# A change to a kernel

A Trainium2 kernel in Tile for eight cores. Each change is traced through the code before it is run; then its result is given, and at the end why.

## The inputs

From the reference program:

~~~python
kernel_name = 'mk_seq_postln_d1_jaxref_r4_962933'
~~~

The reference program's inputs, by name, type and shape, before any split over the cores:

~~~text
L0_attn_x: bfloat16 [1, 4096, 256]
L0_attn_Wqkv: bfloat16 [256, 768]
L0_attn_bqkv: bfloat16 [768]
L0_attn_gamma_q: bfloat16 [256]
L0_attn_beta_q: bfloat16 [256]
L0_attn_gamma_k: bfloat16 [256]
L0_attn_beta_k: bfloat16 [256]
L0_attn_Wo: bfloat16 [256, 256]
L0_attn_bo: bfloat16 [256]
L0_ffn_sg_w: bfloat16 [512, 256]
L0_ffn_su_w: bfloat16 [512, 256]
L0_ffn_sd_w: bfloat16 [256, 512]
L0_ffn_router_w: bfloat16 [8, 256]
L0_ffn_routing_bias: bfloat16 [8]
L0_ffn_wg: bfloat16 [8, 512, 256]
L0_ffn_wu: bfloat16 [8, 512, 256]
L0_ffn_wd: bfloat16 [8, 256, 512]
~~~

## The kernel

This version passes the check below.

~~~python
import ml_dtypes
import numpy as np
import concourse.bass as bass
import concourse.tile as tile
from concourse import mybir
from concourse.dve_ops import TENSOR_MUL_SAT
BF = mybir.dt.bfloat16
F32 = mybir.dt.float32
ACTF = mybir.ActivationFunctionType
OP = mybir.AluOpType
RANKS = ("core_a", "core_b", "hbm")
P = 128
NT = 4
H = 16
D = 16
G = D + 1
WSH = 384
WEX = 3072
def input_shard_spec():
    return {
        "L0_attn_x": (None, RANKS, None),
        "L0_ffn_sg_w": (RANKS, None),
        "L0_ffn_su_w": (RANKS, None),
        "L0_ffn_sd_w": (RANKS, None),
        "L0_ffn_wg": (RANKS, None, None),
        "L0_ffn_wu": (RANKS, None, None),
        "L0_ffn_wd": (RANKS, None, None),
    }
def _const_table():
    p = np.arange(P)[:, None]
    m = np.arange(P)[None, :]
    cols = {}
    cols["ident"] = (p == m)
    cols["causal"] = (p <= m)
    cols["strict"] = (p < m)
    cols["ones"] = np.ones((P, P))
    cols["fold"] = (p % 16 == m % 16)
    cols["row0"] = (p == 0) & (m >= 0)
    cols["block"] = np.repeat((p // 16 == np.arange(8)[None, :])[:, :, None], G, 2).reshape(P, 8 * G)
    offs, parts, at = {}, [], 0
    for k, v in cols.items():
        offs[k] = (at, v.shape[1])
        at += v.shape[1]
        parts.append(np.asarray(v, np.float32))
    return np.concatenate(parts, 1).astype(ml_dtypes.bfloat16), offs
def _rank_table():
    r = np.arange(8)[:, None, None]
    p = np.arange(P)[None, :, None]
    m = np.arange(P)[None, None, :]
    return ((p % 16 == m % 16) & (p // 16 < r)).astype(ml_dtypes.bfloat16).reshape(8 * P, P)
def kernel(tc: tile.TileContext, ins: dict, outs: list) -> None:
    nc = tc.nc
    out = outs[0]
    x = ins["L0_attn_x"]
    pid = nc.partition_id()
    tab, offs = _const_table()
    ctab = nc.inline_tensor(tab, name="ctab")
    rtab = nc.inline_tensor(_rank_table(), name="rtab")
    par = np.stack([(np.arange(P) // 16) % 2 == 0, (np.arange(P) // 16) % 2 == 1], 1).astype(np.float32)
    ptab = nc.inline_tensor(par, name="ptab")
    p = np.arange(P)[:, None]
    FH = mybir.dt.float16
    i8 = nc.inline_tensor(
        np.concatenate(
            [
                np.arange(8)[None, :] + 0 * p,
                512 * np.arange(8)[None, :] + 0 * p,
                p // 16 == np.arange(8)[None, :],
                2 * (np.arange(NT)[None, :] * P + p),
            ],
            1,
        ).astype(np.float32),
        name="i8",
    )
    io = nc.inline_tensor(
        np.concatenate([np.arange(P)[None, :] % 16 + 0 * p, np.arange(256)[None, :] + 0 * p], 1).astype(np.float16),
        name="io",
    )
    V, S, T, GP = nc.vector, nc.scalar, nc.tensor, nc.gpsimd
    import contextlib
    with contextlib.ExitStack() as st:
        cst = st.enter_context(tc.sbuf_pool(name="cst", bufs=1))
        wk = st.enter_context(tc.sbuf_pool(name="wk", bufs=2))
        psA = st.enter_context(tc.psum_pool(name="psA", bufs=4))
        psB = st.enter_context(tc.psum_pool(name="psB", bufs=4))
        def ct(shape, dt, name):
            return cst.tile(shape, dt, name=name)
        xs = ct([P, NT, 256], BF, "xs")
        wqkv = ct([P, 2, 768], BF, "wqkv")
        C = ct([P, tab.shape[1]], BF, "C")
        nc.sync.dma_start(out=xs[:], in_=x[0].rearrange("(b p) c -> p b c", p=P))
        nc.scalar.dma_start(out=C[:], in_=ctab[:, :])
        nc.sync.dma_start(out=wqkv[:], in_=ins["L0_attn_Wqkv"][:, :].rearrange("(h p) n -> p h n", p=P))
        pq = ct([P, 2], F32, "parq")
        nc.scalar.dma_start(out=pq[:], in_=ptab[:, :])
        bq = ct([P, 768], BF, "bq")
        V.memset(bq[:], 0.0)
        nc.scalar.dma_start(out=bq[0:1, :], in_=ins["L0_attn_bqkv"][:].unsqueeze(0))
        gq = ct([P, 4, 2], BF, "gq")
        for i, n in enumerate(["gamma_q", "beta_q"]):
            nc.scalar.dma_start(
                out=gq[:, i, :],
                in_=ins["L0_attn_" + n][:].rearrange("(h p) -> p h", p=P),
                allow_slow_non_contiguous=True,
            )
        gk = ct([P, 2, 256], BF, "gk")
        for i, n in enumerate(["gamma_k", "beta_k"]):
            nc.scalar.dma_start(out=gk[:, i, :], in_=ins["L0_attn_" + n][:].partition_broadcast(P))
        wgn = ct([P, 4, 256], BF, "wgn")
        wun = ct([P, 4, 256], BF, "wun")
        wdn = ct([P, 2, 512], BF, "wdn")
        nc.sync.dma_start(out=wgn[:], in_=ins["L0_ffn_wg"][0].rearrange("(b p) c -> p b c", p=P))
        nc.sync.dma_start(out=wun[:], in_=ins["L0_ffn_wu"][0].rearrange("(b p) c -> p b c", p=P))
        nc.sync.dma_start(out=wdn[:], in_=ins["L0_ffn_wd"][0].rearrange("(b p) c -> p b c", p=P))
        sgu = ct([P, 256], BF, "sgu")
        nc.sync.dma_start(out=sgu[0:64, :], in_=ins["L0_ffn_sg_w"][:, :])
        nc.sync.dma_start(out=sgu[64:128, :], in_=ins["L0_ffn_su_w"][:, :])
        sdn = ct([32, 512], BF, "sdn")
        nc.sync.dma_start(out=sdn[:], in_=ins["L0_ffn_sd_w"][:, :])
        wo = ct([P, 2, 256], BF, "wo")
        nc.sync.dma_start(out=wo[:], in_=ins["L0_attn_Wo"][:, :].rearrange("(h p) n -> p h n", p=P))
        bo = ct([P, 256], BF, "bo")
        V.memset(bo[:], 0.0)
        nc.sync.dma_start(out=bo[0:1, :], in_=ins["L0_attn_bo"][:].unsqueeze(0))
        rwn = ct([8, 256], BF, "rwn")
        nc.sync.dma_start(out=rwn[:], in_=ins["L0_ffn_router_w"][:, :])
        rbb = ct([P, 8], BF, "rbb")
        nc.sync.dma_start(out=rbb[:], in_=ins["L0_ffn_routing_bias"][:].partition_broadcast(P))
        rm = ct([P, P], BF, "rm")
        nc.sync.dma_start(out=rm[:], in_=rtab[bass.ds(pid * P, P), :])
        i8s = ct([P, 28], F32, "i8s")
        nc.sync.dma_start(out=i8s[:], in_=i8[:, :])
        iota8, e512, blk8, tok = i8s[:, 0:8], i8s[:, 8:16], i8s[:, 16:24], i8s[:, 24:28]
        ios = ct([P, 384], FH, "ios")
        nc.sync.dma_start(out=ios[:], in_=io[:, :])
        iom, ioc = ios[:, 0:P], ios[:, P:384]
        def cc_(k):
            a, n = offs[k]
            return C[:, a : a + n]
        ident = cc_("ident")
        s16 = ct([16, 2 * 8 * G], BF, "s16")
        sall = ct([P, 2 * 8 * G], BF, "sall")
        wmine = ct([P, WEX + WSH], BF, "wmine")
        wall = ct([P, 8, WEX + WSH], BF, "wall")
        ymine = ct([P, NT, 256], BF, "ymine")
        yall = ct([P, 8, NT, 256], BF, "yall")
        cc = st.enter_context(
            tc.collective(
                replica_groups=[list(range(8))],
                shared_outs=[sall[:], wall[:], yall[:]],
                sems=3,
            )
        )
        sem_s, sem_w, sem_y = cc.sems
        yT = ct([P, 4096, 2], BF, "yT")
        GP.memset(yT[:], 0.0)
        xT = ct([P, 2, 512], BF, "xT")
        for hf in range(2):
            tp = psB.tile([P, 512], BF, name="tp", tag="b")
            for tb in range(NT):
                T.transpose(tp[:, tb * P : (tb + 1) * P], xs[:, tb, hf * P : (hf + 1) * P], ident)
            if hf == 0:
                V.tensor_copy(xT[:, hf, :], tp[:])
            else:
                S.copy(xT[:, hf, :], tp[:])
        vaug = ct([P, NT, H, G], BF, "vaug")
        V.memset(vaug[:], 1.0)
        qn = ct([P, NT, 256], BF, "qn")
        kn = ct([P, NT, 256], BF, "kn")
        for tb in range(NT):
            ts = slice(tb * P, (tb + 1) * P)
            qk = psA.tile([P, 512], F32, name="qk", tag="a")
            T.matmul(qk[:], cc_("row0"), bq[:, 0:512], start=True, stop=False)
            T.matmul(qk[:], xT[:, 0, ts], wqkv[:, 0, 0:512], start=False, stop=False)
            T.matmul(qk[:], xT[:, 1, ts], wqkv[:, 1, 0:512], start=False, stop=True)
            vp = psB.tile([P, 256], F32, name="vp", tag="b")
            T.matmul(vp[:], cc_("row0"), bq[:, 512:768], start=True, stop=False)
            T.matmul(vp[:], xT[:, 0, ts], wqkv[:, 0, 512:768], start=False, stop=False)
            T.matmul(vp[:], xT[:, 1, ts], wqkv[:, 1, 512:768], start=False, stop=True)
            S.copy(vaug[:, tb, :, 0:D], vp[:].rearrange("p (h g) -> p h g", h=H))
            bs = wk.tile([P, 2, 6], F32, name="bs")
            mv = wk.tile([P, 2, 2], F32, name="mv")
            for i in range(2):
                V.bn_stats(bs[:, i, :], qk[:, i * 256 : (i + 1) * 256])
                V.bn_aggr(mv[:, i, :], bs[:, i, :])
            rs = wk.tile([P, 2], F32, name="rs")
            S.activation(rs[:], mv[:, :, 1], ACTF.Sqrt, scale=256.0 / 255.0)
            V.tensor_scalar(rs[:], rs[:], 1e-6, None, OP.add)
            V.reciprocal(rs[:], rs[:])
            nm = wk.tile([P, 2], F32, name="nm")
            V.scalar_tensor_tensor(nm[:], mv[:, :, 0], -1.0, rs[:], OP.mult, OP.mult)
            S.activation(qn[:, tb, :], qk[:, 0:256], ACTF.Identity, bias=nm[:, 0:1], scale=rs[:, 0:1])
            V.tensor_scalar(kn[:, tb, :], qk[:, 256:512], mv[:, 1, 0:1], rs[:, 1:2], OP.subtract, OP.mult)
            V.tensor_tensor(kn[:, tb, :], kn[:, tb, :], gk[:, 0, :], OP.mult)
            V.tensor_tensor(kn[:, tb, :], kn[:, tb, :], gk[:, 1, :], OP.add)
            V.tensor_tensor(kn[:, tb, :], kn[:, tb, :], kn[:, tb, :], OP.mult)
        kvl = ct([P, NT, 2, 8 * G], BF, "kvl")
        kvp = [psA.tile([P, 8 * G], F32, name="kvp", tag="a") for _ in range(2)]
        for tb in range(NT):
            for hf in range(2):
                T.matmul(
                    kvp[hf][:],
                    kn[:, tb, hf * P : (hf + 1) * P],
                    vaug[:, tb, hf * 8 : hf * 8 + 8, :],
                    start=tb == 0,
                    stop=tb == NT - 1,
                    skip_group_check=True,
                )
                V.tensor_tensor(kvl[:, tb, hf, :], kvp[hf][:], cc_("block"), OP.mult)
        sp = psB.tile([P, 2 * 8 * G], F32, name="sp", tag="b")
        T.matmul(sp[:], cc_("fold"), kvl[:, NT - 1, :, :], start=True, stop=True)
        V.tensor_copy(s16[:], sp[0:16, :])
        inc = cc.remote_dma_broadcast_einops(sall[:], s16[:], remote_sem=sem_s, repeat="R f c -> S (R f) c")
        cc.wait_inc(sem_s, inc, acquire=[sall[:]])
        pieces = []
        for src, base in ((wgn, 0), (wun, 1024)):
            for hf in range(2):
                pieces.append((base + hf * 512, [(src[:, b, hf * P : (hf + 1) * P]) for b in range(4)]))
        for bb in range(2):
            pieces.append((2048 + bb * 512, [wdn[:, j, (2 * bb + i) * P : (2 * bb + i + 1) * P] for i in range(2) for j in range(2)]))
        pieces.append((WEX, [sgu[:, 0:P], sgu[:, P:256]]))
        for n, (base, srcs) in enumerate(pieces):
            tp = psB.tile([P, 512], BF, name="wtp", tag="b")
            for i, s in enumerate(srcs):
                T.transpose(tp[:, i * P : (i + 1) * P], s, ident)
            w = len(srcs) * P
            if n % 2 == 0:
                V.tensor_copy(wmine[:, base : base + w], tp[:, 0:w])
            else:
                S.copy(wmine[:, base : base + w], tp[:, 0:w])
        tp = psB.tile([P, 128], BF, name="wtp2", tag="b")
        for b in range(4):
            T.transpose(tp[:, b * 32 : (b + 1) * 32], sdn[:, b * P : (b + 1) * P], ident[0:32, 0:32])
        V.tensor_copy(wmine[:, WEX + 256 : WEX + 384], tp[:])
        inc = cc.remote_dma_broadcast_einops(wall[:], wmine[:], remote_sem=sem_w, repeat="R p f -> S p R f")
        cc.wait_inc(sem_w, inc, acquire=[wall[:]])
        ab = ct([P, 2, 2, 2], F32, "ab")
        for pr in range(2):
            for i in range(2):
                V.tensor_scalar(ab[:, pr, i, :], gq[:, i, :], pq[:, pr : pr + 1], None, OP.mult)
        qT = ct([P, 2, 2, 512], BF, "qT")
        kT = ct([P, 2, 512], BF, "kT")
        for hf in range(2):
            tp = psB.tile([P, 512], BF, name="tp", tag="b")
            for tb in range(NT):
                T.transpose(tp[:, tb * P : (tb + 1) * P], qn[:, tb, hf * P : (hf + 1) * P], ident)
            for pr in range(2):
                S.activation(
                    qT[:, pr, hf, :], tp[:], ACTF.Square, bias=ab[:, pr, 1, hf : hf + 1], scale=ab[:, pr, 0, hf : hf + 1]
                )
            tp = psB.tile([P, 512], BF, name="tp", tag="b")
            for tb in range(NT):
                T.transpose(tp[:, tb * P : (tb + 1) * P], kn[:, tb, hf * P : (hf + 1) * P], ident)
            V.tensor_copy(kT[:, hf, :], tp[:])
        ops = []
        causal4 = cc_("causal").unsqueeze(1).to_broadcast([P, 4, P])
        for tb in range(NT):
            ts = slice(tb * P, (tb + 1) * P)
            pT = wk.tile([P, H, P], BF, name="pT")
            for j in range(4):
                sc = psA.tile([P, 4, P], F32, name="sc", tag="a")
                rows = slice(32 * j, 32 * j + 32)
                for n in range(4):
                    hf, pr = n // 2, n % 2
                    T.matmul(sc[:, n, :], kT[rows, hf, ts], qT[rows, pr, hf, ts], start=True, stop=True)
                V.tensor_tensor(pT[:, 4 * j : 4 * j + 4, :], sc[:], causal4, OP.mult)
            o = psB.tile([P, H, G], F32, name="o", tag="b")
            ops.append(o)
            for n in range(H):
                j, hf, pr = n // 4, (n % 4) // 2, n % 2
                h = hf * 8 + 2 * j + pr
                T.matmul(o[:, h, :], pT[:, n, :], vaug[:, tb, h, :], start=n == 0, stop=False, skip_group_check=True)
            if tb > 0:
                for hf in range(2):
                    for pr in range(2):
                        T.matmul(
                            o[:, hf * 8 : hf * 8 + 8, :],
                            qT[:, pr, hf, ts],
                            kvl[:, tb - 1, hf, :],
                            start=False,
                            stop=False,
                            skip_group_check=True,
                        )
        rp = psA.tile([P, 2 * 8 * G], F32, name="rp", tag="a")
        T.matmul(rp[:], rm[:], sall[:], start=True, stop=True)
        kvr = ct([P, 2, 8 * G], BF, "kvr")
        for hf in range(2):
            V.tensor_tensor(kvr[:, hf, :], rp[:, hf * 8 * G : (hf + 1) * 8 * G], cc_("block"), OP.mult)
        tp = psB.tile([P, 16], BF, name="rtp", tag="b")
        for hf in range(2):
            T.transpose(tp[:, hf * 8 : hf * 8 + 8], rwn[:, hf * P : (hf + 1) * P], ident[0:8, 0:8])
        rwT = ct([P, 2, 8], BF, "rwT")
        V.tensor_copy(rwT[:], tp[:].rearrange("p (h e) -> p h e", h=2))
        eps = ct([P, 1], F32, "eps")
        V.memset(eps[:], 1e-5)
        x1 = ct([P, NT, 256], F32, "x1")
        hi = ct([P, 512, 2], BF, "hi")
        lo = ct([P, 2, 512], BF, "lo")
        def layernorm(dst, r, eng):
            bs = wk.tile([P, 6], F32, name="lbs")
            mv = wk.tile([P, 2], F32, name="lmv")
            V.bn_stats(bs[:], r)
            V.bn_aggr(mv[:], bs[:])
            rs = wk.tile([P, 1], F32, name="lrs")
            S.activation(rs[:], mv[:, 1:2], ACTF.Sqrt, bias=eps[:])
            V.reciprocal(rs[:], rs[:])
            V.tensor_scalar(dst, r, mv[:, 0:1], rs[:], OP.subtract, OP.mult)
        for tb in range(NT):
            ts = slice(tb * P, (tb + 1) * P)
            o = ops[tb]
            for hf in range(2):
                for pr in range(2):
                    T.matmul(
                        o[:, hf * 8 : hf * 8 + 8, :],
                        qT[:, pr, hf, ts],
                        kvr[:, hf, :],
                        start=False,
                        stop=hf == 1 and pr == 1,
                        skip_group_check=True,
                    )
            z = wk.tile([P, H], F32, name="z")
            V.tensor_scalar(z[:], o[:, :, D], 1e-6, None, OP.add)
            V.reciprocal(z[:], z[:])
            at = wk.tile([P, H, D], BF, name="at")
            V.tensor_tensor(at[:], o[:, :, 0:D], z[:].unsqueeze(2).to_broadcast([P, H, D]), OP.mult)
            tp = psA.tile([P, 256], BF, name="atp", tag="a")
            for hf in range(2):
                T.transpose(tp[:, hf * P : (hf + 1) * P], at[:, hf * 8 : hf * 8 + 8, :], ident)
            aT = wk.tile([P, 2, P], BF, name="aT")
            S.copy(aT[:], tp[:].rearrange("p (h t) -> p h t", h=2))
            pr_ = psA.tile([P, 256], F32, name="prj", tag="a")
            T.matmul(pr_[:], cc_("row0"), bo[:], start=True, stop=False)
            T.matmul(pr_[:], aT[:, 0, :], wo[:, 0, :], start=False, stop=False)
            T.matmul(pr_[:], aT[:, 1, :], wo[:, 1, :], start=False, stop=True)
            r = wk.tile([P, 256], F32, name="r")
            V.tensor_tensor(r[:], pr_[:], xs[:, tb, :], OP.add)
            layernorm(x1[:, tb, :], r[:], V)
            xh = wk.tile([P, 256], BF, name="xh")
            S.copy(xh[:], x1[:, tb, :])
            xl = wk.tile([P, 256], BF, name="xl")
            V.tensor_tensor(xl[:], x1[:, tb, :], xh[:], OP.subtract)
            for src, dst in ((xh, hi[:, ts, :].rearrange("p t h -> p h t")), (xl, lo[:, :, ts])):
                tp = psA.tile([P, 256], BF, name="xtp", tag="a")
                for hf in range(2):
                    T.transpose(tp[:, hf * P : (hf + 1) * P], src[:, hf * P : (hf + 1) * P], ident)
                S.copy(dst, tp[:].rearrange("p (h t) -> p h t", h=2))
        lg = psB.tile([P, NT, 8], F32, name="lg", tag="b")
        for tb in range(NT):
            ts = slice(tb * P, (tb + 1) * P)
            for n, (s, hf) in enumerate([(0, 0), (0, 1), (1, 0), (1, 1)]):
                lhs = hi[:, ts, hf] if s == 0 else lo[:, hf, ts]
                T.matmul(lg[:, tb, :], lhs, rwT[:, hf, :], start=n == 0, stop=n == 3)
        pb = ct([P, NT, 8], F32, "pb")
        V.tensor_tensor(pb[:], lg[:], rbb[:].unsqueeze(1).to_broadcast([P, NT, 8]), OP.add)
        S.activation(pb[:], pb[:], ACTF.Sigmoid)
        mx = ct([P, NT, 8], F32, "mx")
        mi = ct([P, NT, 8], mybir.dt.uint32, "mi")
        for tb in range(NT):
            V.max(mx[:, tb, :], pb[:, tb, :])
            V.max_index(mi[:, tb, :], mx[:, tb, :], pb[:, tb, :])
        mif = ct([P, 2, NT], F32, "mif")
        V.tensor_copy(mif[:], mi[:, :, 0:2].rearrange("p b c -> p c b"))
        oh = ct([P, 2, NT, 8], BF, "oh")
        V.tensor_tensor(
            oh[:],
            iota8.unsqueeze(1).unsqueeze(1).to_broadcast([P, 2, NT, 8]),
            mif[:].unsqueeze(3).to_broadcast([P, 2, NT, 8]),
            OP.is_equal,
        )
        ohs = ct([P, NT, 8], BF, "ohs")
        V.tensor_tensor(ohs[:], oh[:, 0], oh[:, 1], OP.add)
        rk = psB.tile([P, NT + 1, 8], F32, name="rk", tag="b")
        T.matmul(rk[:, 0:NT, :], cc_("strict"), ohs[:], start=True, stop=False, skip_group_check=True)
        for tb in range(NT):
            T.matmul(
                rk[:, tb + 1 :, :],
                cc_("ones"),
                ohs[:, tb, :].unsqueeze(1).to_broadcast([P, NT - tb, 8]),
                start=False,
                stop=tb == NT - 1,
                skip_group_check=True,
            )
        cnt = ct([1, 8], mybir.dt.int32, "cnt")
        V.tensor_scalar(cnt[:], rk[0:1, NT, :], 1.0, None, OP.max)
        R2 = ct([P, NT, 8], F32, "R2")
        V.tensor_tensor(R2[:], rk[:, 0:NT, :], e512.unsqueeze(1).to_broadcast([P, NT, 8]), OP.add)
        pt = ct([P, 2, NT, 8], F32, "pt")
        V.tensor_tensor(pt[:], oh[:], R2[:].unsqueeze(1).to_broadcast([P, 2, NT, 8]), OP.mult)
        pos = ct([P, 8], F32, "pos")
        V.tensor_reduce(pos[:], pt[:], axis=mybir.AxisListType.X, op=OP.add)
        fi = ct([P, 8], mybir.dt.int32, "fi")
        V.tensor_scalar(fi[:], pos[:], 1.0 / 16.0, -0.46875, OP.mult, OP.add)
        fl = ct([P, 8], F32, "fl")
        V.tensor_copy(fl[:], fi[:])
        md = ct([P, 8], F32, "md")
        V.scalar_tensor_tensor(md[:], fl[:], -16.0, pos[:], OP.mult, OP.add)
        FH = mybir.dt.float16
        A = ct([P, 8, P], FH, "A")
        B = ct([P, 8, 256], FH, "B")
        for i in range(8):
            GP.tensor_scalar(A[:, i, :], iom, md[:, i : i + 1], None, OP.is_equal)
            V.tensor_scalar(B[:, i, :], ioc, fl[:, i : i + 1], tok[:, i % NT : i % NT + 1], OP.is_equal, OP.mult)
        ip = psB.tile([P, 256], F32, name="ip", tag="b")
        for i in range(8):
            T.matmul(ip[:], A[:, i, :], B[:, i, :], start=i == 0, stop=i == 7)
        idx = ct([P, 256], mybir.dt.uint16, "idx")
        V.tensor_copy(idx[:], ip[:])
        dd = ct([P, 2, 8, 8], BF, "dd")
        m32 = ct([P, 2, 8], F32, "m32")
        V.tensor_scalar(m32[:, 0, :], fl[:], 32.0, None, OP.mult)
        V.tensor_scalar(m32[:, 1, :], md[:], 2.0, None, OP.mult)
        V.tensor_tensor(
            dd[:],
            blk8.unsqueeze(1).unsqueeze(1).to_broadcast([P, 2, 8, 8]),
            m32[:].unsqueeze(3).to_broadcast([P, 2, 8, 8]),
            OP.mult,
        )
        cp = psB.tile([P, 64], F32, name="cp", tag="b")
        for i in range(2):
            T.matmul(cp[:], cc_("fold"), dd[:, i], start=i == 0, stop=i == 1)
        cidx = ct([P, 64], mybir.dt.uint16, "cidx")
        V.tensor_copy(cidx[:], cp[:])
        sm = ct([P, NT], F32, "sm")
        V.tensor_tensor(sm[:], mx[:, :, 0], mx[:, :, 1], OP.add)
        V.reciprocal(sm[:], sm[:])
        w2 = ct([P, 2, NT], F32, "w2")
        V.tensor_tensor(
            w2[:], mx[:, :, 0:2].rearrange("p b c -> p c b"), sm[:].unsqueeze(1).to_broadcast([P, 2, NT]), OP.mult
        )
        dg = ct([P, 2, NT, P], BF, "dg")
        wB = ct([P, 2, 512, 2], BF, "wB")
        for c in range(2):
            for tb in range(NT):
                V.tensor_scalar(dg[:, c, tb, :], ident, w2[:, c, tb : tb + 1], None, OP.mult)
            wp = psB.tile([P, 512], F32, name="wp", tag="b")
            T.matmul(wp[:], cc_("ones"), dg[:, c], start=True, stop=True)
            S.copy(wB[:, c], wp[:].unsqueeze(2).to_broadcast([P, 512, 2]))
        regs = {}
        for eng, k in ((T, "pe"), (S, "act"), (V, "dve")):
            for e in range(8):
                n = eng.value_load(cnt[0:1, e : e + 1], min_val=1, max_val=512)
                r1, r2 = eng.shape_register(2 * e), eng.shape_register(2 * e + 1)
                eng.move_shape([r1, r2], [[(1, n)], [(2, n)]])
                regs[k, e] = (r1, r2)
        wsg = ct([P, 2, 2, 8, 64], BF, "wsg")
        for hf in range(2):
            for which in range(2):
                a = WEX + hf * P + which * 64
                V.tensor_copy(wsg[:, which, hf], wall[:, :, a : a + 64])
        racc = [psB.tile([P, 2, 256], F32, name="racc", tag="b") for _ in range(2)]
        hT = wk.tile([P, 4, 512], BF, name="hTs")
        for b in range(4):
            gu = []
            for which in range(2):
                ps = psA.tile([P, 512], F32, name="gu", tag="a")
                gu.append(ps)
                for hf in range(2):
                    T.matmul(ps[:], wsg[:, which, hf, 2 * b : 2 * b + 2, :], hi[:, :, hf], start=hf == 0, stop=hf == 1)
            sl = wk.tile([P, 512], BF, name="sl")
            S.activation(sl[:], gu[0][:], ACTF.Silu)
            V.tensor_tensor(hT[:, b, :], gu[1][:], sl[:], OP.mult)
        for tb in range(NT):
            ts = slice(tb * P, (tb + 1) * P)
            for b in range(4):
                rhs = wall[:, :, WEX + 256 + b * 32 : WEX + 288 + b * 32]
                T.matmul(
                    racc[tb // 2][:, tb % 2, :], hT[:, b, ts], rhs,
                    start=b == 0 and tb % 2 == 0, stop=False, skip_group_check=True,
                )
        for e in range(8):
            xe = wk.tile([P, 512, 2], BF, name="xe")
            GP.indirect_copy(xe[:], hi[:], idx[:, e * 32 : e * 32 + 32], True)
            p1, p2 = regs["pe", e]
            a1, a2 = regs["act", e]
            v1, v2 = regs["dve", e]
            hT = wk.tile([P, 4, 512], BF, name="hT")
            for b in range(4):
                gu = []
                for which in range(2):
                    ps = psA.tile([P, 512], F32, name="gu", tag="a")
                    gu.append(ps)
                    for hf in range(2):
                        a = which * 1024 + hf * 512 + b * P
                        T.matmul(
                            ps[:].shape_from_register(p1),
                            wall[:, e, a : a + P],
                            xe[:, :, hf].shape_from_register(p2),
                            start=hf == 0,
                            stop=hf == 1,
                        )
                sl = wk.tile([P, 512], BF, name="sl")
                S.activation(sl[:].shape_from_register(a1), gu[0][:].shape_from_register(a1), ACTF.Silu)
                V.custom_op(
                    TENSOR_MUL_SAT,
                    out=hT[:, b, :].shape_from_register(v1),
                    in0=gu[1][:].shape_from_register(v1),
                    in1=sl[:].shape_from_register(v1),
                    s0=3.3895e38,
                    s1=-3.3895e38,
                )
            for hf in range(2):
                y = psB.tile([P, 512], F32, name="y", tag="b")
                for b in range(4):
                    a = 2048 + b * 256 + hf * P
                    T.matmul(
                        y[:].shape_from_register(p1),
                        wall[:, e, a : a + P],
                        hT[:, b, :].shape_from_register(p1),
                        start=b == 0,
                        stop=b == 3,
                    )
                dst = yT[:, e * 512 : (e + 1) * 512, hf]
                if hf == 0:
                    S.activation(dst.shape_from_register(a2), y[:].shape_from_register(a1), ACTF.Copy)
                else:
                    V.tensor_copy(dst.shape_from_register(v2), y[:].shape_from_register(v1))
        for c in range(2):
            yg = wk.tile([P, 512, 2], BF, name="yg")
            GP.indirect_copy(yg[:], yT[:], cidx[:, c * 32 : c * 32 + 32], True)
            V.tensor_tensor(yg[:], yg[:], wB[:, c], OP.mult)
            for tb in range(NT):
                ts = slice(tb * P, (tb + 1) * P)
                for hf in range(2):
                    T.matmul(
                        racc[tb // 2][:, tb % 2, hf * P : (hf + 1) * P], yg[:, ts, hf], ident,
                        start=False, stop=c == 1 and hf == 1, skip_group_check=True,
                    )
        for tb in range(NT):
            V.tensor_tensor(x1[:, tb, :], racc[tb // 2][:, tb % 2, :], x1[:, tb, :], OP.add)
        for tb in range(NT):
            layernorm(ymine[:, tb, :], x1[:, tb, :], V)
        inc = cc.remote_dma_broadcast_einops(yall[:], ymine[:], remote_sem=sem_y, repeat="R p b c -> S p R b c")
        cc.wait_inc(sem_y, inc, acquire=[yall[:]])
        nc.sync.dma_start(out=out[0].rearrange("(r b p) c -> p r b c", r=8, p=P), in_=yall[:])
~~~

## The check

Each version is built for the chip and then run in the instruction-level simulator with its race detector on. The run must end, and the outputs must be finite and agree with the reference within bounds. A version can fail by a data race, a semaphore race, a deadlock, NaN or inf, wrong values, a read of memory that it has not written, or a refusal by the build. The simulator fills memory that was never written with NaN and refuses most reads of bytes that still belong to an earlier tile. Tile gives a tile its slot at its first write; tiles of one tag take their slots in the order in which the code first writes them, while other ready work may be reordered; a deadlock over slots is found when the kernel is built.

## Change 1, to the kernel above

~~~diff
--- before.py
+++ after.py
@@ -66,20 +66,21 @@
                 np.arange(8)[None, :] + 0 * p,
                 512 * np.arange(8)[None, :] + 0 * p,
                 p // 16 == np.arange(8)[None, :],
-                2 * (np.arange(NT)[None, :] * P + p),
+                np.arange(NT)[None, :] * P + p,
             ],
             1,
         ).astype(np.float32),
         name="i8",
     )
     io = nc.inline_tensor(
-        np.concatenate([np.arange(P)[None, :] % 16 + 0 * p, np.arange(256)[None, :] + 0 * p], 1).astype(np.float16),
+        np.concatenate([np.arange(P)[None, :] % 16 + 0 * p, np.arange(256)[None, :] + 0 * p, p % 16 == np.arange(P)[None, :] % 16], 1).astype(np.float16),
         name="io",
     )
     V, S, T, GP = nc.vector, nc.scalar, nc.tensor, nc.gpsimd
     import contextlib
     with contextlib.ExitStack() as st:
         cst = st.enter_context(tc.sbuf_pool(name="cst", bufs=1))
+        xep = st.enter_context(tc.sbuf_pool(name="xep", bufs=8))
         wk = st.enter_context(tc.sbuf_pool(name="wk", bufs=2))
         psA = st.enter_context(tc.psum_pool(name="psA", bufs=4))
         psB = st.enter_context(tc.psum_pool(name="psB", bufs=4))
@@ -131,9 +132,9 @@
         i8s = ct([P, 28], F32, "i8s")
         nc.sync.dma_start(out=i8s[:], in_=i8[:, :])
         iota8, e512, blk8, tok = i8s[:, 0:8], i8s[:, 8:16], i8s[:, 16:24], i8s[:, 24:28]
-        ios = ct([P, 384], FH, "ios")
+        ios = ct([P, 512], FH, "ios")
         nc.sync.dma_start(out=ios[:], in_=io[:, :])
-        iom, ioc = ios[:, 0:P], ios[:, P:384]
+        iom, ioc, ifold = ios[:, 0:P], ios[:, P:384], ios[:, 384:512]
         def cc_(k):
             a, n = offs[k]
             return C[:, a : a + n]
@@ -152,7 +153,7 @@
             )
         )
         sem_s, sem_w, sem_y = cc.sems
-        yT = ct([P, 4096, 2], BF, "yT")
+        yT = ct([P, 1536, 2], BF, "yT")
         GP.memset(yT[:], 0.0)
         xT = ct([P, 2, 512], BF, "xT")
         for hf in range(2):
@@ -369,19 +370,31 @@
         )
         ohs = ct([P, NT, 8], BF, "ohs")
         V.tensor_tensor(ohs[:], oh[:, 0], oh[:, 1], OP.add)
-        rk = psB.tile([P, NT + 1, 8], F32, name="rk", tag="b")
+        ogt = ct([P, 2, NT, 8], BF, "ogt")
+        V.tensor_tensor(
+            ogt[:],
+            iota8.unsqueeze(1).unsqueeze(1).to_broadcast([P, 2, NT, 8]),
+            mif[:].unsqueeze(3).to_broadcast([P, 2, NT, 8]),
+            OP.is_gt,
+        )
+        rk = psB.tile([P, NT + 2, 8], F32, name="rk", tag="b")
         T.matmul(rk[:, 0:NT, :], cc_("strict"), ohs[:], start=True, stop=False, skip_group_check=True)
         for tb in range(NT):
             T.matmul(
-                rk[:, tb + 1 :, :],
+                rk[:, tb + 1 : NT + 1, :],
                 cc_("ones"),
                 ohs[:, tb, :].unsqueeze(1).to_broadcast([P, NT - tb, 8]),
                 start=False,
-                stop=tb == NT - 1,
+                stop=False,
                 skip_group_check=True,
             )
-        cnt = ct([1, 8], mybir.dt.int32, "cnt")
-        V.tensor_scalar(cnt[:], rk[0:1, NT, :], 1.0, None, OP.max)
+        for i in range(8):
+            T.matmul(
+                rk[:, NT + 1, :], cc_("ones"), ogt[:, i // NT, i % NT, :], start=False, stop=i == 7, skip_group_check=True
+            )
+        cnt = ct([1, 16], mybir.dt.int32, "cnt")
+        V.tensor_scalar(cnt[:, 0:8], rk[0:1, NT, :], 1.0, None, OP.max)
+        V.tensor_copy(cnt[:, 8:16], rk[0:1, NT + 1, :])
         R2 = ct([P, NT, 8], F32, "R2")
         V.tensor_tensor(R2[:], rk[:, 0:NT, :], e512.unsqueeze(1).to_broadcast([P, NT, 8]), OP.add)
         pt = ct([P, 2, NT, 8], F32, "pt")
@@ -398,28 +411,30 @@
         A = ct([P, 8, P], FH, "A")
         B = ct([P, 8, 256], FH, "B")
         for i in range(8):
-            GP.tensor_scalar(A[:, i, :], iom, md[:, i : i + 1], None, OP.is_equal)
+            V.tensor_scalar(A[:, i, :], iom, md[:, i : i + 1], None, OP.is_equal)
             V.tensor_scalar(B[:, i, :], ioc, fl[:, i : i + 1], tok[:, i % NT : i % NT + 1], OP.is_equal, OP.mult)
         ip = psB.tile([P, 256], F32, name="ip", tag="b")
         for i in range(8):
             T.matmul(ip[:], A[:, i, :], B[:, i, :], start=i == 0, stop=i == 7)
-        idx = ct([P, 256], mybir.dt.uint16, "idx")
-        V.tensor_copy(idx[:], ip[:])
-        dd = ct([P, 2, 8, 8], BF, "dd")
-        m32 = ct([P, 2, 8], F32, "m32")
-        V.tensor_scalar(m32[:, 0, :], fl[:], 32.0, None, OP.mult)
-        V.tensor_scalar(m32[:, 1, :], md[:], 2.0, None, OP.mult)
+        idx = ct([P, 257], mybir.dt.uint16, "idx")
+        V.memset(idx[:], 0)
+        V.tensor_copy(idx[:, 0:256], ip[:])
+        off = ct([P, 8], F32, "off")
+        V.tensor_copy(off[:], rk[:, NT + 1, :])
+        R3 = ct([P, NT, 8], F32, "R3")
+        V.tensor_tensor(R3[:], rk[:, 0:NT, :], off[:].unsqueeze(1).to_broadcast([P, NT, 8]), OP.add)
+        V.tensor_tensor(pt[:], oh[:], R3[:].unsqueeze(1).to_broadcast([P, 2, NT, 8]), OP.mult)
+        pc = ct([P, 8], F32, "pc")
+        V.tensor_reduce(pc[:], pt[:], axis=mybir.AxisListType.X, op=OP.add)
+        dd = ct([P, 8, 8], FH, "dd")
         V.tensor_tensor(
-            dd[:],
-            blk8.unsqueeze(1).unsqueeze(1).to_broadcast([P, 2, 8, 8]),
-            m32[:].unsqueeze(3).to_broadcast([P, 2, 8, 8]),
-            OP.mult,
+            dd[:], blk8.unsqueeze(1).to_broadcast([P, 8, 8]), pc[:].unsqueeze(2).to_broadcast([P, 8, 8]), OP.mult
         )
         cp = psB.tile([P, 64], F32, name="cp", tag="b")
-        for i in range(2):
-            T.matmul(cp[:], cc_("fold"), dd[:, i], start=i == 0, stop=i == 1)
-        cidx = ct([P, 64], mybir.dt.uint16, "cidx")
-        V.tensor_copy(cidx[:], cp[:])
+        T.matmul(cp[:], ifold, dd[:], start=True, stop=True)
+        cidx = ct([P, 65], mybir.dt.uint16, "cidx")
+        V.memset(cidx[:], 0)
+        V.tensor_copy(cidx[:, 0:64], cp[:])
         sm = ct([P, NT], F32, "sm")
         V.tensor_tensor(sm[:], mx[:, :, 0], mx[:, :, 1], OP.add)
         V.reciprocal(sm[:], sm[:])
@@ -435,13 +450,16 @@
             wp = psB.tile([P, 512], F32, name="wp", tag="b")
             T.matmul(wp[:], cc_("ones"), dg[:, c], start=True, stop=True)
             S.copy(wB[:, c], wp[:].unsqueeze(2).to_broadcast([P, 512, 2]))
-        regs = {}
+        regs, offr = {}, {}
         for eng, k in ((T, "pe"), (S, "act"), (V, "dve")):
             for e in range(8):
                 n = eng.value_load(cnt[0:1, e : e + 1], min_val=1, max_val=512)
                 r1, r2 = eng.shape_register(2 * e), eng.shape_register(2 * e + 1)
                 eng.move_shape([r1, r2], [[(1, n)], [(2, n)]])
                 regs[k, e] = (r1, r2)
+            if k != "pe":
+                for e in range(8):
+                    offr[k, e] = eng.value_load(cnt[0:1, 8 + e : 9 + e], min_val=0, max_val=1024)
         wsg = ct([P, 2, 2, 8, 64], BF, "wsg")
         for hf in range(2):
             for which in range(2):
@@ -467,9 +485,16 @@
                     racc[tb // 2][:, tb % 2, :], hT[:, b, ts], rhs,
                     start=b == 0 and tb % 2 == 0, stop=False, skip_group_check=True,
                 )
-        for e in range(8):
-            xe = wk.tile([P, 512, 2], BF, name="xe")
-            GP.indirect_copy(xe[:], hi[:], idx[:, e * 32 : e * 32 + 32], True)
+        U32 = mybir.dt.uint32
+        hi32 = hi[:].rearrange("p t h -> p (t h)").bitcast(U32)
+        yT32 = yT[:, 0:1024, :].rearrange("p t h -> p (t h)").bitcast(U32)
+        def dispatch(e):
+            xe = xep.tile([P, 516, 2], BF, name="xe")
+            GP.indirect_copy(
+                xe[:].rearrange("p t h -> p (t h)").bitcast(U32), hi32, idx[:, e * 32 : e * 32 + 33], True
+            )
+            return xe
+        def up(e, xe):
             p1, p2 = regs["pe", e]
             a1, a2 = regs["act", e]
             v1, v2 = regs["dve", e]
@@ -484,7 +509,7 @@
                         T.matmul(
                             ps[:].shape_from_register(p1),
                             wall[:, e, a : a + P],
-                            xe[:, :, hf].shape_from_register(p2),
+                            xe[:, 0:512, hf].shape_from_register(p2),
                             start=hf == 0,
                             stop=hf == 1,
                         )
@@ -498,8 +523,11 @@
                     s0=3.3895e38,
                     s1=-3.3895e38,
                 )
+            return hT
+        def down(e, hT):
+            p1, p2 = regs["pe", e]
             for hf in range(2):
-                y = psB.tile([P, 512], F32, name="y", tag="b")
+                y = yps[hf]
                 for b in range(4):
                     a = 2048 + b * 256 + hf * P
                     T.matmul(
@@ -509,15 +537,27 @@
                         start=b == 0,
                         stop=b == 3,
                     )
-                dst = yT[:, e * 512 : (e + 1) * 512, hf]
                 if hf == 0:
-                    S.activation(dst.shape_from_register(a2), y[:].shape_from_register(a1), ACTF.Copy)
+                    S.copy(yT[:, bass.ds(offr["act", e], 512), hf], y[:])
                 else:
-                    V.tensor_copy(dst.shape_from_register(v2), y[:].shape_from_register(v1))
+                    V.tensor_copy(yT[:, bass.ds(offr["dve", e], 512), hf], y[:])
+        yps = [psB.tile([P, 512], F32, name="y", tag="b") for _ in range(2)]
+        for y in yps:
+            V.memset(y[:], 0.0)
+        xes = [dispatch(e) for e in range(8)]
+        prev = None
+        for e in range(8):
+            h = up(e, xes[e])
+            if prev is not None:
+                down(e - 1, prev)
+            prev = h
+        down(7, prev)
         for c in range(2):
-            yg = wk.tile([P, 512, 2], BF, name="yg")
-            GP.indirect_copy(yg[:], yT[:], cidx[:, c * 32 : c * 32 + 32], True)
-            V.tensor_tensor(yg[:], yg[:], wB[:, c], OP.mult)
+            yg = wk.tile([P, 516, 2], BF, name="yg")
+            GP.indirect_copy(
+                yg[:].rearrange("p t h -> p (t h)").bitcast(U32), yT32, cidx[:, c * 32 : c * 32 + 33], True
+            )
+            V.tensor_tensor(yg[:, 0:512], yg[:, 0:512], wB[:, c], OP.mult)
             for tb in range(NT):
                 ts = slice(tb * P, (tb + 1) * P)
                 for hf in range(2):
~~~

### Trace

1. Hunks in diff order.
 - `i8` last columns lose the factor 2. `io` gains 128 columns. Pool `xep` with 8 buffers is added.
 - `ios` becomes `[P, 512]`, with new view `ifold`.
 - `yT` shrinks from 4096 to 1536 rows.
 - `ogt` is added, `rk` grows to NT+2 rows, eight matmuls fill row NT+1, and `cnt` becomes `[1, 16]`.
 - `A` moves from GpSimd to VectorE. `idx` is `[P, 257]`, `cidx` is `[P, 65]`, and `off`, `R3`, `pc` and an fp16 `dd` are new.
 - `offr` holds eight offset registers each on ScalarE and VectorE.
 - The expert loop is split into `dispatch`, `up` and `down`. The gathers use uint32 views. `yps` are two lasting PSUM tiles on tag `b`. `down` writes 512 full columns at a runtime offset.
 - The final gather reads `yT32` into a 516-row `yg`.

2. Constants. `io` has 128 + 256 + 128 = 512 columns, matching `ios`. `ifold` is 384:512, the new block `p % 16 == m % 16`. Concatenating integers and booleans gives integers before the cast. Values up to 255 are exact in fp16. `tok` now tops out at 3*128+127 = 511, also exact in fp16.

3. Does `ogt` give an exclusive prefix? `iota8 > mif` is one for every expert above the chosen one. The eight matmuls with `cc_("ones")` take i//NT = 0,1 and i%NT = 0..3, so all 1024 choices are summed. Row NT+1, column e counts choices with expert below e. Column 0 is 0; column 7 is at most 1024.

4. PSUM bits of `rk`. Only the first matmul has `start=True`, over rows 0..3. The Trainium skill's PSUM page says that such a matmul clears the bits of the whole bank on the quadrants written. Row 5 is first hit by i=0 with `start=False`, so it overwrites, and i=1..7 add. Row 4 starts the same way at tb=0. The limited slice `rk[:, tb + 1 : NT + 1, :]` has 4−tb rows, equal to the broadcast. The moved `stop` changes no data, since that page gives the last flag no effect. The tile is 48 fp32, within one bank.

5. `cnt[:, 0:8]` and `cnt[:, 8:16]` are both written from `rk` before the loads. ScalarE and VectorE load columns 8..15 with bounds 0..1024, the true range. The counts keep bounds 1..512: an expert is chosen at most once per token. Eight more live registers per engine are needed; the register limit is not printed, so a small doubt stays.

6. Slot indices. `pos` still uses `R2` with `e512`, so `fl` and `md` address 512 slots per expert. `ip` at [m, col] is the token whose position is 16*col+m%16, now undoubled. `idx` holds 0..511, and unused slots hold 0. `hi32` has 512*2*2/4 = 512 words, so a word index is a token and carries both halves. The undoubled index and the uint32 element agree.

7. Are 33 index columns for 516 outputs short or uninitialized? 516/16 = 32.25, so 33 columns are needed. For e=0 they are 0:33; for e=3, 96:129; for e=7, 224:257, the full width. Column 256 is zero through `V.memset(idx[:], 0)`, which precedes `V.tensor_copy(idx[:, 0:256], ip[:])` and overlaps it, so Tile orders them. The last four outputs read word 0 or the next expert's tokens, all in range. They land in `xe[:, 512:516]`, which the matmul's `xe[:, 0:512, hf]` does not take. Whether the instruction accepts 528 available indices for 516 outputs is not shown; the rounded-up count is consistent, but a doubt remains.

8. Combine indices. `pt` is rewritten with `R3` = rank + `off` after `pos` was reduced from it. `pc` is at most 1023, exact in fp16. `cp[m, i*8+blk]` = `pc[blk*16 + m%16, i]`, a single nonzero term. Column c*32+tb*8+blk is token/16 within choice c, as the gather needs. Both operands of that matmul are fp16. For c=1 columns 32:65 fit `cidx`, with column 64 zeroed. `yT32` has 1024 words, so index 1023 fits.

9. `yT` bounds. `bass.ds(offr, 512)` ends at most at 1024+512 = 1536, the new size. Suppose counts 130, 120, ...: e=0 writes rows 0..511, e=1 writes 130..641, and e=2 starts at 250. Each expert's surplus tail covers only later rows, and later experts overwrite them provided `down` keeps order. `down(0)` follows `up(1)`, `down(6)` follows `up(7)`, and `down(7)` is last. Half 0 is always ScalarE and half 1 always VectorE. Could overlapping writes be reordered? Both are writes to one tile on one engine, and Tile tracks write-after-write; a register offset cannot prove disjointness. An empty expert uses n=1 and its rows are overwritten by the next expert, or lie at 1024 and above. This closes.

10. Are the surplus columns of `y` defined? `V.memset(y[:], 0.0)` writes all 512 fp32 columns of both `yps`. A matmul with n=130 and `start=True` clears bits but not data, by the PSUM page. Columns past n hold zero or an older expert's finite result. `S.copy(..., y[:])` therefore reads written bytes. Reuse by expert e+1 waits on the copy of e through Tile's tracking. The fp32 memset suits PSUM's 4-byte write rule.

11. Slots on tag `b`: four. After the two `wp` tiles come two `racc`, then two `yps`, and no later tag `b` tile. `racc` lives to the final additions and `yps` to `down(7)`, so four slots suffice. On tag `a`, `gu` takes two per block from four. For `hT`, two buffers: `up(1)` holds slot 1 while h0 waits; `up(2)` needs slot 0, freed by `down(0)`, which is written before it. No cycle. `xep` has eight slots for eight `xe`, so no gather waits for one.

12. Is there SBUF room? `xe` is 516*2*2 = 2064 bytes, padded to 2080, times 8 = 16640. `yT` gives back 10240 and the old `xe` pair 4096. Small tiles add about 544 net. Growth is near 2848. Full sum in bytes: constants through `lo` 134080; routing tiles 2400; `A`, `B`, `dg`, `wB`, `wsg` 16384; `xep` 16640; `wk` 2*18784 = 37568. Total 207072 against about 208 KiB. It fits by about 5,700.

13. Engines. `A` on VectorE has one SBUF tensor and a pointer scalar, all from partition 0, so no quadrant mismatch. The gathers on GpSimd touch SBUF only. The GpSimd page warns that consecutive Pool instructions are no barrier between cores. Index columns are taken per group of 16 partitions and the data stay in their partitions, so no gather needs another core's fresh output. ScalarE writes `yT` half 0 and VectorE half 1, distinct bytes even when unsynchronized. The gather of `yT32` overlaps both and waits for them.

14. The final `yg[:, 0:512]` times `wB[:, c]` has shape `[P, 512, 2]` on both sides, and the matmuls take `ts` within 512. Rows 512..515 of `yg` are written and unused. All 1024 packed rows have a real expert result, since counts sum to 1024.

15. Nothing found fails. The riskiest new access is the full-width write at `yT[:, bass.ds(offr["act", e], 512), hf]`, closed by `yT = ct([P, 1536, 2], BF, "yT")` and the ascending `down` calls. What remains is the builder's acceptance of 516 outputs with 33 columns and of the extra registers. The forecast is a pass.

Verdict before the run: it passes the check (chance of passing: 76 in 100).

### Result

The version passed the check.

## Why change 1 passed

A near version read memory that it had not written, or went out of bounds:

~~~text
concourse.bass_interp.WorkerFailure: Worker process crashed during simulation: 1 (exit code 1), 2 (exit code 1), 3 (exit code 1), 4 (exit code 1), 5 (exit code 1), 6 (exit code 1), 7 (exit code 1), 8 (exit code 1)
Worker 1 raised RuntimeError: Attempt to read data for psum tensor y_1513 (id: 96) accessed memory that's potentially conflicting with
- wp_873 (line 450, id: 68)
(The other workers' errors are in this exception's `raised`, and on stderr.)
~~~

From that version to this one:

~~~diff
--- before.py
+++ after.py
@@ -528,5 +528,5 @@
             p1, p2 = regs["pe", e]
             for hf in range(2):
-                y = psB.tile([P, 512], F32, name="y", tag="b")
+                y = yps[hf]
                 for b in range(4):
                     a = 2048 + b * 256 + hf * P
@@ -542,4 +542,7 @@
                 else:
                     V.tensor_copy(yT[:, bass.ds(offr["dve", e], 512), hf], y[:])
+        yps = [psB.tile([P, 512], F32, name="y", tag="b") for _ in range(2)]
+        for y in yps:
+            V.memset(y[:], 0.0)
         xes = [dispatch(e) for e in range(8)]
         prev = None
~~~

The easiest place to break was the full-width evacuation in `down`. The expert's matmuls write only `y[:].shape_from_register(p1)`, that is n columns. The new copies read all 512: `S.copy(yT[:, bass.ds(offr["act", e], 512), hf], y[:])` and the VectorE twin.

The near version took a fresh tile per expert and half, `y = psB.tile([P, 512], F32, name="y", tag="b")`. Columns past n then still belonged to whatever held the slot earlier. The message names exactly that: a read of `y_1513` meets bytes of `wp_873`, an earlier tile of the same tag `b`.

This version allocates two tiles once and runs `V.memset(y[:], 0.0)` over all their columns before any expert. Every later full read meets bytes written under the same tile: zeros, or an older expert's finite results. The rule on ownership comes from the check and the message. That a matmul with `start=True` leaves unwritten data alone is the Trainium skill's PSUM page.

The surplus columns do reach `yT`, but only at rows past the expert's own. Experts run in ascending order, so the next ones overwrite them. Rows from 1024 on are outside `yT32`. The largest offset, 1024, plus 512 meets the 1536 rows of `yT`.

On a chip. No chip run of this version is shown, and a pass in the simulator leaves that open.

The trace in hindsight. Step 10 decided it: the memset gives all 512 columns of both `yps` an owner and a value.

Step 13 holds: `GP.memset(yT[:], 0.0)` is the only other Pool writer of gathered data, and it shares the partition map; the gathered expert results come from ScalarE and VectorE.

Recounted and sound: the 4+1 rank and count rows of `rk` plus the prefix row, 6*8 = 48 fp32; 33 index columns for 516 outputs; row end 1536.

Step 12 does not itemise its sums, but the printed tile shapes, each padded to 32 bytes, give the same 207072. The run also settles the doubts on registers (step 5) and 528 indices for 516 outputs (step 7).

To carry over. When a register-shaped PSUM write is followed by a fixed full-width read, check that the columns past the runtime count were written under that same tile, and that the surplus copied out is later overwritten or never read.
